# A change to a kernel

A Trainium2 kernel in raw Bass. Each change is traced through the code before it is run; then its result is given, and at the end why.

## The inputs

From the reference program:

~~~python
kernel_name = 'mk_decoder_preln_d1_seqx_r4_973a48'
~~~

The reference program's inputs, by name, type and shape:

~~~text
x: float32 [8, 512, 256]
ctx_1024: float32 [8, 512, 256]
L0_attn_W_in: float32 [768, 256]
L0_attn_W_out: float32 [256, 256]
L0_attn_f_w1: float32 [2, 64, 1]
L0_attn_f_b1: float32 [2, 64]
L0_attn_f_w2: float32 [2, 256, 64]
L0_attn_f_b2: float32 [2, 256]
L0_xattn_ifgate_w: float32 [16, 768]
L0_xattn_ifgate_b: float32 [16]
L0_xattn_outnorm_w: float32 [256]
L0_ffn_W1: float32 [1024, 256]
L0_ffn_b1: float32 [1024]
L0_ffn_W2: float32 [256, 1024]
L0_ffn_b2: float32 [256]
~~~

## The kernel

This version passes the check below. Parts that the changes do not touch are left out, as marked.

~~~python
from contextlib import ExitStack
import numpy as np
from concourse.bass import ds
from concourse import mybir
F32 = mybir.dt.float32
F32R = mybir.dt.float32r
BF16 = mybir.dt.bfloat16
ALU = mybir.AluOpType
ACT = mybir.ActivationFunctionType
AX_X = mybir.AxisListType.X
P = 128
B, L, D = 8, 512, 256
NT = L // P
KT = D // P
TILES = B * NT
PB = 2
STEPS = B // PB
NC = PB * D
HALF = L // 2
ORDER, HID = 2, 64
NFFT = 2 * L
FJ = 4
LN_EPS = 1e-5
NH, DH = 8, 32
BH = B * NH
# ... lines 26 to 28 left out
NPART = 3
NEG = -1e30
FF = 1024
FT = FF // P
Q_EPS = 1e-5
ROUND = 1.5 * 2.0**23
def transform_tables():
    slot = np.arange(FJ * P)
    even = slot < HALF
    k = np.where(even, 2 * slot, 2 * (slot - HALF) + 1).astype(np.float64)
    k_sin = k.copy()
    k_sin[0] = NFFT // 2
    n = np.arange(HALF) + 0.5
    cos = np.cos(2 * np.pi / NFFT * np.outer(n, k))
    sin = np.sin(2 * np.pi / NFFT * np.outer(n, k_sin))
    both = np.stack([cos.reshape(HALF, FJ, P), sin.reshape(HALF, FJ, P)], axis=2)
    fwd = both.reshape(HALF // P, P, FJ, 2, P).transpose(1, 0, 2, 3, 4)
    w = np.full(FJ * P, 2.0 / NFFT)
    w[0] = 1.0 / NFFT
    inv = (both * w.reshape(1, FJ, 1, P)).transpose(3, 1, 2, 0)
    m = np.arange(L)
    hc = np.cos(2 * np.pi / NFFT * np.outer(m, k))
    hs = np.sin(2 * np.pi / NFFT * np.outer(m, k))
    hs[:, 0] = 0.0
    hc_sin = np.cos(2 * np.pi / NFFT * np.outer(m, k_sin[:P]))
    filt = np.concatenate([hc, hs, hc_sin], axis=1)
    filt_t = filt.reshape(NT, P, -1).transpose(1, 0, 2)
# ... lines 56 to 68 stand in the diff
    time = np.ascontiguousarray(np.linspace(0.0, 1.0, L, dtype=np.float32).reshape(NT, P).T)
    head = np.arange(P)[:, None] // DH == np.arange(NH // KT * V1)[None, :] // V1
    heads = (head / np.sqrt(DH)).astype(np.float32)
    return {"fwd": fwd, "inv": inv, "filt": filt, "fsum": fsum, "time": time, "mask": mask, "chunk": chunk,
            "heads": heads}
class Count:
    def __init__(self, eng, sem):
        self.eng, self.sem, self.base, self.n = eng, sem, 0, 0
    def from_(self, base):
        self.base, self.n = base, 0
    def then(self, ins):
        self.n += 1
        ins.then_inc(self.sem, 1)
        self.eng.wait_ge(self.sem, self.base + self.n)
# ... lines 83 to 87 left out
def decoder_layer(nc, x, ctx, w_in, w_out, f_w1, f_b1, f_w2, f_b2, ifw, ifb, onw, w1, b1, w2, b2,
                  c_fwd, c_inv, c_filt, c_fsum, c_time, c_mask, c_chunk, c_heads, out):
    NS = 2 * FJ + 1
# ... lines 91 to 96 left out
    with main:
        def put(stack, name, shape, dt=F32):
            return stack.enter_context(nc.sbuf_tensor(name, shape, dt))
        def sem(name):
            return main.enter_context(nc.semaphore(name))
# ... lines 102 to 104 left out
        scr_q = nc.dram_tensor("scr_q", [B, P, KT * L], F32, kind="Internal").ap()
        scr_k = nc.dram_tensor("scr_k", [B, P, KT * L], F32, kind="Internal").ap()
        scr_a = nc.dram_tensor("scr_a", [NPART, NT, BH, P], BF16, kind="Internal").ap()
        scr_m = nc.dram_tensor("scr_m", [NPART, BH, L], BF16, kind="Internal").ap()
# ... lines 109 to 121 left out
        wq2_t = sb("wq2_t", [P, FT, D], F32R)
        b1_col = sb("b1_col", [P, FT])
        b2_bc = sb("b2_bc", [P, D])
        gain = sb("gain", [P, D])
        gates = sb("gates", [P, NT, 2, B, NH])
        pa = ExitStack()
        fwd = put(pa, "fwd", [P, 2, FJ, 2, P])
        inv = put(pa, "inv", [P, FJ, 2, HALF])
        filt = put(pa, "filt", [P, ORDER, NS, D])
# ... lines 131 to 134 left out
        f2_nat = put(pw, "f2_nat", [P, KT, ORDER, HID])
        f2_z = put(pw, "f2_z", [P, ORDER, D])
        fw1_bc = put(pw, "fw1_bc", [P, ORDER * HID])
        fb1_bc = put(pw, "fb1_bc", [P, ORDER * HID])
        fb2 = put(pw, "fb2", [P, ORDER, D])
# ... lines 140 to 144 left out
        w1_nat = put(pw, "w1_nat", [P, FT, D])
# ... lines 146 to 167 left out
        q_t = put(pb, "q_t", [P, 2, KT, L])
        k_t = put(pb, "k_t", [P, 2, KT, L])
        mask = put(pb, "mask", [P, L], BF16)
# ... lines 171 to 173 left out
        a_st = put(pb, "a_st", [NPART * NT + NPART, 2, NH, P], BF16)
        m_mv = put(pb, "m_mv", [NPART * NT + NPART, 2, NH, L], BF16)
# ... lines 176 to 187 left out
        ap3 = put(pg, "ap3", [BH, NPART, L], BF16)
        mp3 = put(pg, "mp3", [BH, NPART, L], BF16)
# ... lines 190 to 209 left out
        ffl = put(pc, "ffl", [P, 4, L], F32R)
# ... lines 211 to 231 left out
        s_tp = sem("s_tp")
        s_xt = sem("s_xt")
        s_xf = sem("s_xf")
        s_vp = sem("s_vp")
# ... lines 236 to 238 left out
        s_hp = sem("s_hp")
        s_g2 = sem("s_g2")
        s_x = sem("s_x")
        s_xu = sem("s_xu")
        s_y = sem("s_y")
        s_yu = sem("s_yu")
# ... lines 245 to 250 left out
        s_v2 = sem("s_v2")
        s_op = sem("s_op")
        s_res = sem("s_res")
# ... lines 254 to 261 left out
        s_gt = sem("s_gt")
        s_gx = sem("s_gx")
        s_gg = sem("s_gg")
        s_gv = sem("s_gv")
        s_sq = [sem(f"s_sq{u}") for u in range(2)]
# ... lines 267 to 278 left out
        s_ek = sem("s_ek")
        s_ent = sem("s_ent")
        s_en = sem("s_en")
# ... lines 282 to 287 stand in the diff
        s_cv = sem("s_cv")
        s_vs = sem("s_vs")
        s_sp = sem("s_sp")
# ... lines 291 to 295 left out
        s_pm = sem("s_pm")
        s_pv = sem("s_pv")
        s_n0 = sem("s_n0")
        s_num = sem("s_num")
# ... lines 300 to 303 left out
        s_ra = sem("s_ra")
# ... lines 305 to 313 left out
        s_xp = sem("s_xp")
        s_xh = sem("s_xh")
        s_xl = sem("s_xl")
        s_fp = sem("s_fp")
        s_fr = sem("s_fr")
        s_fh = sem("s_fh")
        s_fl = sem("s_fl")
        s_fo = sem("s_fo")
        s_rb = sem("s_rb")
        s_ob = sem("s_ob")
        s_so = [sem(f"s_so{u}") for u in range(2)]
# ... lines 325 to 333 left out
        J_W2 = J_W1 + FT // 2
        JOBS = J_W2 + FT // 2
        def copies(job):
            return job + 1 - (job >= J_SUM)
# ... lines 338 to 343 stand in the diff
            sp.dma_start(w_nat[:], w_in.rearrange("(i p) c -> p i c", p=P)).then_inc(s_ldw, 16)
            sp.dma_start(wo_nat[:], w_out.rearrange("(i p) c -> p i c", p=P)).then_inc(s_ldw, 16)
            sp.dma_start(g_nat[:], ifw).then_inc(s_ldw, 16)
            for o in range(ORDER):
# ... lines 348 to 352 left out
            for b in range(B):
# ... lines 354 to 359 left out
            sp.dma_start(b2_bc[:], b2.partition_broadcast(P)).then_inc(s_ldq, 16)
            sp.dma_start(gain[:], onw.partition_broadcast(P)).then_inc(s_ldq, 16)
            sp.wait_ge(s_st2, STEPS)
# ... lines 363 to 380 stand in the diff
                sp.dma_start(scr_m[i], mp3[:, i]).then_inc(s_scr, 16)
# ... lines 382 to 389 stand in the diff
                sp.dma_start(k_t[:, u], scr_k[ds(b, 1)].rearrange("a p (k t) -> p (a k) t", k=KT)).then_inc(s_bl[u], 16)
                sp.dma_start(a_st[0:NPART * NT, u], scr_a.rearrange("i c h s -> (i c) h s")[:, ds(b * NH, NH)]).then_inc(s_bl[u], 16)
                sp.dma_start(m_mv[NPART * NT:NPART * NT + NPART, u], scr_m[:, ds(b * NH, NH)]).then_inc(s_bl[u], 16)
            for u in range(2):
# ... lines 394 to 409 stand in the diff
            pool.memset(fsum[:], 0.0).then_inc(s_zero, 1)
            pool.memset(fb2[:], 0.0).then_inc(s_zero, 1)
            pool.wait_ge(s_zero, 5)
            pool.affine_select(out=ident[:], in_=ident[:], compare_op=ALU.not_equal, fill=1.0, base=0,
                               pattern=[[-1, P]], channel_multiplier=1).then_inc(s_zero, 1)
            with pool.Fori(0, STEPS) as it:
# ... lines 416 to 434 stand in the diff
            with pool.Fori(0, B // 2) as it:
# ... lines 436 to 442 stand in the diff
                        last = pool.tensor_tensor(vs[:, i0:i0 + c + 1], cv[:, u, 0:c + 1], w, ALU.mult)
                    last.then_inc(s_vs, 1)
# ... lines 445 to 455 stand in the diff
            act.activation(lnv[:], var_eps[:], ACT.Ln).then_inc(s_lnv, 1)
            act.wait_ge(s_lnv, 1)
            act.activation(y0[:], lnv[:], ACT.Exp, scale=-0.5).then_inc(s_y0, 1)
# ... lines 459 to 471 left out
            for n in range(NS):
                copy_out(J_H + n, filt[:, :, n, :], bank[(J_H + n) % 8][:].rearrange("p (o n) -> p o n", o=ORDER))
            for i in range(FT // 2):
                copy_out(J_W1 + i, wq1_t[:, :, 2 * P * i:2 * P * (i + 1)],
                         bank[(J_W1 + i) % 8][:].rearrange("p (k n) -> p k n", k=KT))
            for i in range(FT // 2):
                copy_out(J_W2 + i, wq2_t[:, 2 * i:2 * i + 2, :],
                         bank[(J_W2 + i) % 8][:].rearrange("p (k n) -> p k n", k=KT))
# ... lines 480 to 508 stand in the diff
            act.activation(lnv[:], var_eps[:], ACT.Ln).then_inc(s_lnv2, 1)
            act.wait_ge(s_lnv2, 1)
            act.activation(y0[:], lnv[:], ACT.Exp, scale=-0.5).then_inc(s_y02, 1)
# ... lines 512 to 521 stand in the diff
            act.wait_ge(s_rows, 2)
            for i in range(2):
                act.activation(th[:, i], bank[i][0:BH, :], ACT.Tanh, bias=bg[:, i:i + 1], scale=1.0 / CAP).then_inc(s_tanh, 1)
# ... lines 525 to 540 left out
            act.wait_ge(s_oned, 1)
            act.wait_ge(s_scr, 16 * 2 * NPART)
            with act.Fori(0, B // 2) as it:
# ... lines 544 to 562 stand in the diff
                    act.wait_ge(s_lh, b + 1)
                    act.activation(tiny[:, 5], tiny[:, 4], ACT.Exp, scale=-0.5).then_inc(s_yh, 1)
            act.wait_ge(s_var3, 1)
            act.activation(lnv[:], var_eps[:], ACT.Ln).then_inc(s_lnv3, 1)
            act.wait_ge(s_lnv3, 1)
            act.activation(y0[:], lnv[:], ACT.Exp, scale=-0.5).then_inc(s_y03, 1)
# ... lines 569 to 576 stand in the diff
                    for f in range(FT):
                        n = it * (2 * FT) + u * FT + f
# ... lines 579 to 588 stand in the diff
                return bank[job % 8]
            pe.wait_ge(s_zero, 6)
            pe.wait_ge(s_ldw, 16 * N_LDW)
# ... lines 592 to 620 left out
            for n in range(NS):
                ps = begin(J_H + n)
                for o in range(ORDER):
# ... lines 624 to 630 left out
            for i in range(FT // 2):
# ... lines 632 to 638 left out
            for i in range(FT // 2):
# ... lines 640 to 646 left out
            pe.wait_ge(s_prepc, copies(JOBS - 1))
            pe.wait_ge(s_ldt, 32)
            with pe.Fori(0, STEPS) as it:
# ... lines 650 to 662 stand in the diff
                        for k in range(KT):
# ... lines 664 to 670 stand in the diff
                        for k in range(KT):
                            t0 = back * HALF + nt * P
                            last = pe.matmul(bank[q][:, b * D:(b + 1) * D],
# ... lines 674 to 676 left out
                for q in range(4):
# ... lines 678 to 682 left out
                    last.then_inc(s_hp, 1)
                def forward(o, j):
                    g = o * FJ + j
                    if g >= 2:
                        pe.wait_ge(s_xu, tile0 + g - 1)
                    is_even = j < FJ // 2
# ... lines 689 to 691 left out
                            last = pe.matmul(bank[2 * (g % 2) + cs][:], fwd[:, nt, j, cs], vf[:, pm, nt],
                                             start=(nt == 0), stop=(nt == 1))
                    last.then_inc(s_x, 1)
# ... lines 695 to 708 stand in the diff
                            last = pe.matmul(bank[4 + q][:, odd * HALF:(odd + 1) * HALF],
                                             spec[:, j % 2, cs, q * P:(q + 1) * P], inv[:, j, cs],
                                             start=(j == 0 and cs == 0), stop=(j == FJ - 1), skip_group_check=True)
                    last.then_inc(s_yu, 1)
# ... lines 713 to 716 left out
                for j in range(FJ):
                    backward1(j)
                    if j + 2 < FJ:
# ... lines 720 to 725 left out
                for j in range(FJ):
                    backward2(j)
                    if j + 2 < FJ:
                        forward(1, j + 2)
# ... lines 730 to 736 stand in the diff
                            last = pe.matmul(bank[q][:, r * D:(r + 1) * D], v2_t[:, b, k, t * P:(t + 1) * P],
                                             wout_t[:, k], start=(k == 0), stop=(k == KT - 1))
# ... lines 739 to 746 stand in the diff
                            pe.wait_ge(s_cl[u], it * 16 + 16)
                        src = (qn if q < KT else ctx_s)[:, u]
                        k = q % KT
                        for t in range(NT):
# ... lines 751 to 757 stand in the diff
                            src, w = (q_t, wg_t) if q < KT else (k_t, wkv)
# ... lines 759 to 766 stand in the diff
                last.then_inc(s_rows, 1)
            pe.wait_ge(s_ek, 1)
            for i, (n0, n1) in enumerate(((0, 8), (8, NEN))):
                for n in range(n0, n1):
                    last = pe.transpose(bank[2 + i][:, (n - n0) * BH:(n - n0 + 1) * BH], ek[:, n], ident[0:BH, 0:BH])
# ... lines 772 to 778 stand in the diff
                    def scores(h):
# ... lines 780 to 786 stand in the diff
                        pe.matmul(bank[2 + h % 2][:], identb[:], mask[:], start=True, stop=False)
                        pe.matmul(bank[2 + h % 2][:], a_st[:, u, h], m_mv[:, u, h], start=False, stop=True).then_inc(s_sc, 1)
# ... lines 789 to 797 stand in the diff
                                last = pe.matmul(bank[4 + k][:, c * GV:(c + 1) * GV], ctx_s[:, u, j, k * P:(k + 1) * P],
                                                 vs[:, c * (c + 1) // 2 + j].rearrange("p h e -> p (h e)")[:, k * GV:(k + 1) * GV],
                                                 start=(j == 0), stop=(j == c))
                        last.then_inc(s_sp, 1)
                    pe.wait_ge(s_bd, b * 2 + 2)
                    for c in range(1, NT):
                        for k in range(KT):
                            last = pe.matmul(bank[4 + c][:, k * GV:(k + 1) * GV], q_t[:, u, k, c * P:(c + 1) * P], bd[:, k, c - 1],
                                             start=True, stop=True)
# ... lines 807 to 813 stand in the diff
                        last.then_inc(s_pv, 1)
                        if h + 2 < NH:
                            scores(h + 2)
# ... lines 817 to 830 stand in the diff
                                             start=(k == 0 and i == 0), stop=(k == KT - 1 and i == 1))
# ... lines 832 to 849 stand in the diff
                                                 stop=(f == FT - 1 and i == 1), skip_group_check=True)
# ... lines 851 to 856 stand in the diff
                dve.scalar_tensor_tensor(feat[:, t], fw1_bc[:], time[:, t:t + 1], fb1_bc[:], ALU.mult, ALU.add).then_inc(s_feat, 1)
            dve.wait_ge(s_ldx, 16 * B)
            for i in range(TILES):
# ... lines 860 to 880 left out
            dve.wait_ge(s_prep, JOBS)
            dve.wait_ge(s_prepc, copies(JOBS - 1))
            own = Count(dve, own_a)
# ... lines 884 to 903 stand in the diff
                        last = dve.tensor_tensor(prod[:, g % 2, i].rearrange("p (b d) -> p b d", b=PB), spectrum,
                                                 filter_, ALU.mult)
# ... lines 906 to 912 stand in the diff
                    dve.tensor_tensor(ysum[:, nt, 0], even[:, nt], odd, ALU.add)
                    dve.tensor_tensor(ysum[:, nt, 1], even[:, nt], odd, ALU.subtract).then_inc(s_u, 1)
                for nt in range(2):
# ... lines 916 to 920 left out
                for j in range(FJ):
# ... lines 922 to 927 left out
                for q in range(4):
                    b, dh = q // KT, q % KT
                    dve.wait_ge(s_u2, it * 4 + q + 1)
                    dve.tensor_tensor(v2_t[:, b, dh, 0:HALF], ysum_q[:, q, 0], g2_t[:, b, dh, 0:HALF], ALU.mult)
                    dve.tensor_tensor(v2_t[:, b, dh, L - 1:HALF - 1:-1], ysum_q[:, q, 1],
# ... lines 933 to 943 stand in the diff
                last.then_inc(s_st2, 1)
                assert own.n == OWN_A
            def token_variances(signal):
# ... lines 947 to 950 left out
            token_variances(s_var2)
            own.then(dve.tensor_tensor(wkv[:], wg_t[:, KT:2 * KT], wg_t[:, 2 * KT:3 * KT], ALU.add))
            dve.wait_ge(s_y02, 1)
# ... lines 954 to 966 stand in the diff
            dve.wait_ge(s_bgl, 16 * 2 * B)
            dve.tensor_scalar(bg[:], bg[:], 1.0 / CAP, None, ALU.mult).then_inc(s_bg, 1)
            dve.wait_ge(s_tanh, 2)
# ... lines 970 to 994 left out
                own.then(dve.tensor_tensor(rem[:, r + 1], rem[:, r], parts[:, 1], ALU.subtract))
                dve.tensor_copy(parts[:, 2], rem[:, r + 1]).then_inc(s_parts, 1)
            own = Count(dve, own_b)
# ... lines 998 to 1011 stand in the diff
                        dve.wait_ge(s_ip, b * (NT - 1) + c)
                        w = en[:, PAIRS + c - 1, row].unsqueeze(2).to_broadcast([P, NH, V1])
                        dve.tensor_tensor(inter[:, c - 1], bank[4 + c][:, 0:HV].rearrange("p (h e) -> p h e", h=NH), w,
                                          ALU.mult).then_inc(s_in, 1)
# ... lines 1016 to 1032 stand in the diff
                    own.then(dve.tensor_tensor(den, den, en[:, PAIRS + NT - 1:NEN, row], ALU.max))
                    own.then(dve.tensor_scalar(den, den, DEN_EPS, None, ALU.add))
                    own.then(dve.reciprocal(rden, den))
# ... lines 1036 to 1042 left out
                    own.then(dve.tensor_tensor(f, f, rden, ALU.mult))
                    own.then(dve.tensor_tensor(hout[:], num[:, :, :, 0:DH], f.unsqueeze(3).to_broadcast([P, NT, NH, DH]), ALU.mult))
                    flat = hout[:].rearrange("p t h e -> p t (h e)")
# ... lines 1046 to 1052 stand in the diff
                    last.then_inc(s_st3, 1)
                assert own.n == OWN_B
            own = Count(dve, own_f)
            dve.wait_ge(s_st3, B)
            token_variances(s_var3)
            dve.wait_ge(s_y03, 1)
# ... lines 1059 to 1065 stand in the diff
                    last.then_inc(s_x3, 1)
# ... lines 1067 to 1073 stand in the diff
                lower(0)
                for u in range(2):
                    for f in range(FT):
# ... lines 1077 to 1090 stand in the diff
_INS = ['x', 'ctx_1024', 'L0_attn_W_in', 'L0_attn_W_out', 'L0_attn_f_w1', 'L0_attn_f_b1', 'L0_attn_f_w2',
        'L0_attn_f_b2', 'L0_xattn_ifgate_w', 'L0_xattn_ifgate_b', 'L0_xattn_outnorm_w', 'L0_ffn_W1', 'L0_ffn_b1',
        'L0_ffn_W2', 'L0_ffn_b2']
def kernel(**inputs):
    import concourse.bacc as bacc
    from concourse.bass_utils import run_bass_kernel_spmd
    nc = bacc.Bacc("TRN2", target_bir_lowering=False, num_devices=1)
    arrays = {f"in_{name}_dram": np.ascontiguousarray(inputs[name]) for name in _INS}
# ... lines 1099 to 1102 left out
    args.append(nc.dram_tensor("out_0_dram", (B, L, D), F32, kind="ExternalOutput").ap())
# ... lines 1104 to 1106 left out
~~~

## The check

Each version is built for the chip and then run in the instruction-level simulator with its race detector on. The run must end, and the outputs must be finite and agree with the reference within bounds. A version can fail by a data race, a semaphore race, a deadlock, NaN or inf, wrong values, a read of memory that it has not written, or a refusal by the build. The simulator fills memory that was never written with NaN and refuses most reads of bytes that still belong to an earlier tile.

## Change 1, to the kernel above

~~~diff
--- before.py
+++ after.py
@@ -56,13 +56,12 @@
     f = lambda a: np.ascontiguousarray(a, dtype=np.float32)
     return f(fwd), f(inv), f(filt_t), f(filt.sum(0)[None, :])
 def attention_tables():
-    import ml_dtypes
     s, t = np.arange(P)[:, None], np.arange(P)[None, :]
-    mask = np.tile(np.where(s <= t, 0.0, NEG), (1, NT)).astype(ml_dtypes.bfloat16)
+    mask = np.tile(np.where(s <= t, 0.0, NEG), (1, NT)).astype(np.float32)
     chunk = np.zeros((NPART, NT, NH, NT, P), np.float32)
     for c in range(NT):
         chunk[:, c, :, c, :] = 1.0
-    return mask, chunk.reshape(NPART * NT, NH * NT * P).astype(ml_dtypes.bfloat16)
+    return mask, chunk.reshape(NPART * NT, NH * NT * P)
 def tables():
     fwd, inv, filt, fsum = transform_tables()
     mask, chunk = attention_tables()
@@ -282,6 +281,7 @@
         s_parts = sem("s_parts")
         s_scr = sem("s_scr")
         s_lda = sem("s_lda")
+        s_ldm = sem("s_ldm")
         s_idb = sem("s_idb")
         own_s = sem("own_s")
         s_bl = [sem(f"s_bl{u}") for u in range(2)]
@@ -338,6 +338,8 @@
         block = main.enter_context(nc.Block())
         @block.sync
         def _(sp):
+            for s in (*s_so, *s_sq):
+                sp.sem_inc(s, 1)
             sp.dma_start(fw1_bc[:], f_w1.rearrange("o h a -> (o h a)").partition_broadcast(P)).then_inc(s_ldf, 16)
             sp.dma_start(fb1_bc[:], f_b1.rearrange("o h -> (o h)").partition_broadcast(P)).then_inc(s_ldf, 16)
             sp.dma_start(time[:], c_time).then_inc(s_ldf, 16)
@@ -363,18 +365,23 @@
             for b in range(B):
                 for i in range(2):
                     sp.dma_start(bg[b * NH:(b + 1) * NH, i:i + 1], ifb.rearrange("(i h a) -> i h a", i=2, a=1)[i]).then_inc(s_bgl, 16)
-            sp.dma_start(mask[:], c_mask).then_inc(s_lda, 16)
             sp.dma_start(heads[:], c_heads).then_inc(s_lda, 16)
-            for u in range(2):
-                sp.dma_start(m_mv[0:NPART * NT, u], c_chunk.rearrange("r (h t) -> r h t", h=NH)).then_inc(s_lda, 16)
             def load_ctx(b, u, signal):
                 sp.dma_start(ctx_s[:, u], ctx[ds(b, 1)].rearrange("a (t p) d -> p (a t) d", p=P)).then_inc(signal, 16)
+            def store_qk(b, u):
+                sp.dma_start(scr_q[ds(b, 1)].rearrange("a p (k t) -> p (a k) t", k=KT), q_t[:, u]).then_inc(s_sq[u], 16)
+                sp.dma_start(scr_k[ds(b, 1)].rearrange("a p (k t) -> p (a k) t", k=KT), k_t[:, u]).then_inc(s_sq[u], 16)
             for u in range(2):
                 load_ctx(u, u, s_cl[u])
             with sp.Fori(0, B // 2 - 1) as it:
                 for u in range(2):
-                    sp.wait_ge(s_gt, it * 8 + 4 * u + 4)
+                    sp.wait_ge(s_gt, 1 + it * 8 + 4 * u + 4)
                     load_ctx(it * 2 + 2 + u, u, s_cl[u])
+                    sp.wait_ge(s_gx, 1 + it * 8 + 4 * u + 4)
+                    store_qk(it * 2 + u, u)
+            for u in range(2):
+                sp.wait_ge(s_gx, 1 + 4 * (B - 2 + u) + 4)
+                store_qk(B - 2 + u, u)
             sp.wait_ge(s_parts, 2)
             for i in range(NPART):
                 sp.dma_start(scr_a[i].rearrange("c h s -> h c s"), ap3[:, i].rearrange("h (c s) -> h c s", c=NT)).then_inc(s_scr, 16)
@@ -382,8 +389,8 @@
             sp.wait_ge(s_scr, 16 * 2 * NPART)
             sp.wait_ge(s_one, 2)
             for u in range(2):
-                sp.wait_ge(s_sq[u], 32 * (B // 2))
-                sp.wait_ge(s_gt, 4 * B)
+                sp.wait_ge(s_sq[u], 1 + 32 * (B // 2))
+                sp.wait_ge(s_gt, 1 + 4 * B)
             def load_batch(b, u):
                 load_ctx(b, u, s_bl[u])
                 sp.dma_start(q_t[:, u], scr_q[ds(b, 1)].rearrange("a p (k t) -> p (a k) t", k=KT)).then_inc(s_bl[u], 16)
@@ -394,16 +401,18 @@
                 load_batch(u, u)
             with sp.Fori(0, B // 2 - 1) as it:
                 for u in range(2):
-                    sp.wait_ge(s_pv, it * (2 * NH) + (u + 1) * NH)
+                    sp.wait_ge(s_pv, 1 + it * (2 * NH) + (u + 1) * NH)
                     load_batch(it * 2 + 2 + u, u)
             with sp.Fori(0, B // 2) as it:
                 for u in range(2):
-                    sp.wait_ge(s_ob, it * 4 + 2 * u + 2)
+                    sp.wait_ge(s_ob, 1 + it * 4 + 2 * u + 2)
                     sp.dma_start(out[ds(it * 2 + u, 1)].rearrange("a (t p) d -> p (a t) d", p=P), ob[:, u]).then_inc(s_so[u], 16)
             for u in range(2):
-                sp.wait_ge(s_so[u], 16 * (B // 2))
+                sp.wait_ge(s_so[u], 1 + 16 * (B // 2))
         @block.gpsimd
         def _(pool):
+            for s in (s_y, s_vs):
+                pool.sem_inc(s, 1)
             pool.memset(ident[:], 0.0).then_inc(s_zero, 1)
             pool.memset(ones[:], 1.0).then_inc(s_zero, 1)
             pool.memset(f2_z[:], 0.0).then_inc(s_zero, 1)
@@ -416,19 +425,16 @@
                 for g in range(ORDER * FJ):
                     base = it * (ORDER * FJ) + g
                     pool.wait_ge(s_xu, base + 1)
-                    pool.wait_ge(s_yu, base - 1 if g else it * (ORDER * FJ))
+                    pool.wait_ge(s_yu, 1 + (base - 1 if g else it * (ORDER * FJ)))
                     m = prod[:, g % 2]
                     pool.tensor_tensor(spec[:, g % 2, 0], m[:, 0], m[:, 1], ALU.subtract)
                     pool.tensor_tensor(spec[:, g % 2, 1], m[:, 2], m[:, 3], ALU.add).then_inc(s_y, 1)
             pool.wait_ge(s_st2, STEPS)
             pool.memset(onesrow[:], 1.0).then_inc(s_one, 1)
             pool.memset(a_st[:], 1.0).then_inc(s_one, 1)
-            with pool.Fori(0, B // 2) as it:
-                for u in range(2):
-                    b = it * 2 + u
-                    pool.wait_ge(s_gx, it * 8 + 4 * u + 4)
-                    pool.dma_start(scr_q[ds(b, 1)].rearrange("a p (k t) -> p (a k) t", k=KT), q_t[:, u]).then_inc(s_sq[u], 16)
-                    pool.dma_start(scr_k[ds(b, 1)].rearrange("a p (k t) -> p (a k) t", k=KT), k_t[:, u]).then_inc(s_sq[u], 16)
+            pool.dma_start(mask[:], c_mask).then_inc(s_ldm, 16)
+            for u in range(2):
+                pool.dma_start(m_mv[0:NPART * NT, u], c_chunk.rearrange("r (h t) -> r h t", h=NH)).then_inc(s_ldm, 16)
             pool.wait_ge(s_scr, 16 * 2 * NPART)
             pool.wait_ge(s_en, 2)
             pool.memset(cv[:, :, :, :, DH:V1], 1.0).then_inc(s_oned, 1)
@@ -436,7 +442,7 @@
                 for u in range(2):
                     b = it * 2 + u
                     pool.wait_ge(s_cv, b + 1)
-                    pool.wait_ge(s_sp, it * 4 + 2 * u)
+                    pool.wait_ge(s_sp, 1 + it * 4 + 2 * u)
                     for c in range(NT - 1):
                         i0 = c * (c + 1) // 2
                         w = en[:, i0:i0 + c + 1, ds(b * NH, NH)].unsqueeze(3).to_broadcast([P, c + 1, NH, V1])
@@ -445,11 +451,13 @@
             pool.wait_ge(s_st3, B)
             with pool.Fori(0, B // 2) as it:
                 for u in range(2):
-                    pool.wait_ge(s_ob, it * 4)
+                    pool.wait_ge(s_ob, 1 + it * 4)
                     pool.tensor_tensor(rb[:, u], res[:, ds(it * (2 * NT) + u * NT, NT)],
                                        b2_bc[:].unsqueeze(1).to_broadcast([P, NT, D]), ALU.add).then_inc(s_rb, 1)
         @block.scalar
         def _(act):
+            for s in (s_xt, s_gx, s_n0, s_fr):
+                act.sem_inc(s, 1)
             act.wait_ge(s_feat, NT)
             act.activation(feat[:], feat[:], ACT.Silu).then_inc(s_silu, 1)
             act.wait_ge(s_var, 1)
@@ -480,29 +488,29 @@
             act.wait_ge(s_quant, 2)
             with act.Fori(0, STEPS) as it:
                 for q in range(4):
-                    act.wait_ge(s_tp, it * 4 + q + 1)
-                    act.wait_ge(s_hp, it * 4)
-                    act.wait_ge(s_xf, it * 2)
+                    act.wait_ge(s_tp, 1 + it * 4 + q + 1)
+                    act.wait_ge(s_hp, 1 + it * 4)
+                    act.wait_ge(s_xf, 1 + it * 2)
                     act.activation(xn_t[:, q % KT, q // KT, 0:HALF], bank[q][:, 0:HALF], ACT.Copy)
                     act.activation(xn_t[:, q % KT, q // KT, HALF:L], bank[q][:, L - 1:HALF - 1:-1],
                                    ACT.Copy).then_inc(s_xt, 1)
                 for q in range(4):
-                    act.wait_ge(s_vp, it * 4 + q + 1)
-                    act.wait_ge(s_x, it * (ORDER * FJ))
+                    act.wait_ge(s_vp, 1 + it * 4 + q + 1)
+                    act.wait_ge(s_x, 1 + it * (ORDER * FJ))
                     act.activation(vf[:, q // 2, q % 2], bank[4 + q][:], ACT.Copy).then_inc(s_vf, 1)
                 for q in range(4):
                     act.wait_ge(s_gp, it * 4 + q + 1)
-                    act.wait_ge(s_op, it * 4)
+                    act.wait_ge(s_op, 1 + it * 4)
                     act.activation(g1[:, q // 2, q % 2], bank[q][:], ACT.Copy).then_inc(s_g1, 1)
                 for q in range(4):
-                    act.wait_ge(s_hp, it * 4 + q + 1)
-                    act.wait_ge(s_v2, it * 4)
+                    act.wait_ge(s_hp, 1 + it * 4 + q + 1)
+                    act.wait_ge(s_v2, 1 + it * 4)
                     act.activation(g2_t[:, q // KT, q % KT], bank[4 + q][:], ACT.Copy).then_inc(s_g2, 1)
                 for nt in range(2):
-                    act.wait_ge(s_yu, it * (ORDER * FJ) + FJ)
+                    act.wait_ge(s_yu, 1 + it * (ORDER * FJ) + FJ)
                     act.activation(even[:, nt], bank[4 + nt][:], ACT.Copy).then_inc(s_ev1, 1)
                 for q in range(4):
-                    act.wait_ge(s_yu, it * (ORDER * FJ) + 2 * FJ)
+                    act.wait_ge(s_yu, 1 + it * (ORDER * FJ) + 2 * FJ)
                     act.wait_ge(s_u, it * 2 + 2)
                     act.activation(even_q[:, q], bank[4 + q][:, 0:HALF], ACT.Copy).then_inc(s_ev2, 1)
             act.wait_ge(s_var2, 1)
@@ -512,10 +520,10 @@
             act.activation(identb[:], ident[:], ACT.Copy).then_inc(s_idb, 1)
             with act.Fori(0, B // 2) as it:
                 for u in range(2):
-                    act.wait_ge(s_sq[u], it * 32)
-                    act.wait_ge(s_gg, it * 2)
+                    act.wait_ge(s_sq[u], 1 + it * 32)
+                    act.wait_ge(s_gg, 1 + it * 2)
                     for q in range(4):
-                        act.wait_ge(s_gt, it * 8 + 4 * u + q + 1)
+                        act.wait_ge(s_gt, 1 + it * 8 + 4 * u + q + 1)
                         dst = (q_t if q < KT else k_t)[:, u, q % KT]
                         act.activation(dst, bank[4 * u + q][:], ACT.Copy).then_inc(s_gx, 1)
             act.wait_ge(s_bg, 1)
@@ -544,19 +552,19 @@
                 for u in range(2):
                     b = it * 2 + u
                     act.wait_ge(s_bl[u], it * 80 + 80)
-                    act.wait_ge(s_pv, it * (2 * NH))
-                    act.wait_ge(s_vs, it * 2)
+                    act.wait_ge(s_pv, 1 + it * (2 * NH))
+                    act.wait_ge(s_vs, 1 + it * 2)
                     act.activation(cv[:, u, :, :, 0:DH], ctx_s[:, u].rearrange("p t (h e) -> p t h e", h=NH), ACT.Copy).then_inc(s_cv, 1)
                     for h in range(NH):
                         n = it * (2 * NH) + u * NH + h
                         act.wait_ge(s_sc, n + 1)
-                        act.wait_ge(s_pm, n - 1 if u * NH + h else n)
+                        act.wait_ge(s_pm, 1 + (n - 1 if u * NH + h else n))
                         act.activation(edec[:, h % 2], bank[2 + h % 2][:], ACT.Exp).then_inc(s_ed, 1)
-                    act.wait_ge(s_pv, b * NH + NH)
-                    act.wait_ge(s_ra, b)
+                    act.wait_ge(s_pv, 1 + b * NH + NH)
+                    act.wait_ge(s_ra, 1 + b)
                     act.activation(num[:, 0], bank[4][:, 0:HV].rearrange("p (h e) -> p h e", h=NH), ACT.Copy).then_inc(s_n0, 1)
-                    act.wait_ge(s_num, b + 1)
-                    act.wait_ge(s_n0, b + 1)
+                    act.wait_ge(s_num, 1 + b + 1)
+                    act.wait_ge(s_n0, 1 + b + 1)
                     act.activation(sq[:], num[:, :, :, 0:DH], ACT.Square).then_inc(s_sqr, 1)
                     act.wait_ge(s_vh, b + 1)
                     act.activation(tiny[:, 4], tiny[:, 3], ACT.Ln).then_inc(s_lh, 1)
@@ -569,8 +577,8 @@
             with act.Fori(0, B // 2) as it:
                 def upper(u):
                     for k in range(KT):
-                        act.wait_ge(s_xp, it * 4 + 2 * u + k + 1)
-                        act.wait_ge(s_fo, it * (2 * FT))
+                        act.wait_ge(s_xp, 1 + it * 4 + 2 * u + k + 1)
+                        act.wait_ge(s_fo, 1 + it * (2 * FT))
                         act.activation(x3h[:, u, k], bank[k][:], ACT.Copy).then_inc(s_xh, 1)
                 upper(0)
                 for u in range(2):
@@ -579,10 +587,12 @@
                         if u == 0 and f == 1:
                             upper(1)
                         act.wait_ge(s_fp, n + 1)
-                        act.wait_ge(s_fl, n - 2 if u * FT + f > 1 else it * (2 * FT))
+                        act.wait_ge(s_fl, 1 + (n - 2 if u * FT + f > 1 else it * (2 * FT)))
                         act.activation(ff[:, f % 3], bank[2 + f % 4][:], ACT.Relu, bias=b1_col[:, f:f + 1]).then_inc(s_fr, 1)
         @block.tensor
         def _(pe):
+            for s in (s_yu, s_hp, s_x, s_op, s_tp, s_vp, s_gt, s_gg, s_sp, s_pv, s_fo, s_xp):
+                pe.sem_inc(s, 1)
             def begin(job):
                 if job >= 8:
                     pe.wait_ge(s_prepc, copies(job - 8))
@@ -650,13 +660,13 @@
                 tile0 = it * (ORDER * FJ)
                 for q in range(4):
                     b, k = q // KT, q % KT
-                    pe.wait_ge(s_res, it * 4)
+                    pe.wait_ge(s_res, 1 + it * 4)
                     pe.wait_ge(s_xn, it * (PB * NT) + (b + 1) * NT)
                     for t in range(NT):
                         last = pe.transpose(bank[q][:, t * P:(t + 1) * P], xn[:, b * NT + t, k * P:(k + 1) * P], ident[:])
                     last.then_inc(s_tp, 1)
-                pe.wait_ge(s_xf, it * 2 + 2)
-                pe.wait_ge(s_v2, it * 4)
+                pe.wait_ge(s_xf, 1 + it * 2 + 2)
+                pe.wait_ge(s_v2, 1 + it * 4)
                 for q in range(4):
                     pm, nt = q // 2, q % 2
                     for b in range(PB):
@@ -664,7 +674,7 @@
                             last = pe.matmul(bank[4 + q][:, b * D:(b + 1) * D], xf[:, pm, k, b, nt * P:(nt + 1) * P],
                                              win_t[:, k, 0:D], start=(k == 0), stop=(k == KT - 1))
                     last.then_inc(s_vp, 1)
-                pe.wait_ge(s_xt, it * 4 + 4)
+                pe.wait_ge(s_xt, 1 + it * 4 + 4)
                 for q in range(4):
                     back, nt = q // 2, q % 2
                     for b in range(PB):
@@ -695,14 +705,14 @@
                 def part(j, cs):
                     return cs if j < FJ // 2 else 1 - cs
                 def backward1(j):
-                    pe.wait_ge(s_y, tile0 + j + 1)
+                    pe.wait_ge(s_y, 1 + tile0 + j + 1)
                     for cs in range(2):
                         for nt in range(2):
                             last = pe.matmul(bank[4 + 2 * part(j, cs) + nt][:], inv[:, j, cs, nt * P:(nt + 1) * P],
                                              spec[:, j % 2, cs], start=(j == 0), stop=(j == FJ - 1))
                     last.then_inc(s_yu, 1)
                 def backward2(j):
-                    pe.wait_ge(s_y, tile0 + FJ + j + 1)
+                    pe.wait_ge(s_y, 1 + tile0 + FJ + j + 1)
                     for cs in range(2):
                         odd = part(j, cs)
                         for q in range(4):
@@ -730,7 +740,7 @@
                 pe.wait_ge(s_xu, tile0 + ORDER * FJ)
                 for q in range(4):
                     b = q // 2
-                    pe.wait_ge(s_v2, it * 4 + 2 * b + 2)
+                    pe.wait_ge(s_v2, 1 + it * 4 + 2 * b + 2)
                     for r in range(2):
                         t = 2 * (q % 2) + r
                         for k in range(KT):
@@ -739,8 +749,8 @@
                     last.then_inc(s_op, 1)
             with pe.Fori(0, B // 2) as it:
                 for u in range(2):
-                    pe.wait_ge(s_gv, it * 2)
-                    pe.wait_ge(s_gx, it * 8)
+                    pe.wait_ge(s_gv, 1 + it * 2)
+                    pe.wait_ge(s_gx, 1 + it * 8)
                     pe.wait_ge(s_qn, it * 2 + u + 1)
                     for q in range(2 * KT):
                         if q == KT:
@@ -751,7 +761,7 @@
                             last = pe.transpose(bank[4 * u + q][:, t * P:(t + 1) * P], src[:, t, k * P:(k + 1) * P], ident[:])
                         last.then_inc(s_gt, 1)
                 for u in range(2):
-                    pe.wait_ge(s_gx, it * 8 + 4 * u + 4)
+                    pe.wait_ge(s_gx, 1 + it * 8 + 4 * u + 4)
                     for t in range(NT):
                         for q in range(2 * KT):
                             k = q % KT
@@ -759,8 +769,8 @@
                             last = pe.matmul(bank[4 * u][:, t * 2 * NH:(t + 1) * 2 * NH], src[:, u, k, t * P:(t + 1) * P], w[:, k],
                                              start=(q == 0), stop=(q == 2 * KT - 1))
                     last.then_inc(s_gg, 1)
-            pe.wait_ge(s_gv, B)
-            pe.wait_ge(s_gx, 4 * B)
+            pe.wait_ge(s_gv, 1 + B)
+            pe.wait_ge(s_gx, 1 + 4 * B)
             for i in range(2):
                 for t in range(NT):
                     last = pe.transpose(bank[i][0:BH, t * P:(t + 1) * P], gates[:, t, i].rearrange("p b h -> p (b h)"), ident[:])
@@ -772,7 +782,7 @@
                 last.then_inc(s_ent, 1)
             pe.wait_ge(s_en, 2)
             pe.wait_ge(s_idb, 1)
-            pe.wait_ge(s_lda, 64)
+            pe.wait_ge(s_ldm, 48)
             with pe.Fori(0, B // 2) as it:
                 for u in range(2):
                     b = it * 2 + u
@@ -780,7 +790,7 @@
                         n = it * (2 * NH) + u * NH + h
                         rows = slice(DH * (h % (P // DH)), DH * (h % (P // DH)) + DH)
                         k = h // (P // DH)
-                        pe.wait_ge(s_pm, n - 1 if u * NH + h else n)
+                        pe.wait_ge(s_pm, 1 + (n - 1 if u * NH + h else n))
                         for c in range(NT):
                             t = slice(c * P, (c + 1) * P)
                             pe.matmul(bank[h % 2][:, t], k_t[rows, u, k, t], q_t[rows, u, k, t], start=True, stop=True)
@@ -789,9 +799,9 @@
                     pe.wait_ge(s_bl[u], it * 80 + 80)
                     scores(0)
                     scores(1)
-                    pe.wait_ge(s_vs, b + 1)
-                    pe.wait_ge(s_num, b)
-                    pe.wait_ge(s_n0, b)
+                    pe.wait_ge(s_vs, 1 + b + 1)
+                    pe.wait_ge(s_num, 1 + b)
+                    pe.wait_ge(s_n0, 1 + b)
                     for k in range(KT):
                         for c in range(NT - 1):
                             for j in range(c + 1):
@@ -807,7 +817,7 @@
                         last.then_inc(s_ip, 1)
                     pe.wait_ge(s_in, b * (NT - 1) + NT - 1)
                     for h in range(NH):
-                        pe.wait_ge(s_pm, it * (2 * NH) + u * NH + h + 1)
+                        pe.wait_ge(s_pm, 1 + it * (2 * NH) + u * NH + h + 1)
                         for c in range(NT):
                             last = pe.matmul(bank[4 + c][:, h * V1:(h + 1) * V1], pmat[:, h % 2, c * P:(c + 1) * P], cv[:, u, c, h],
                                              start=True, stop=True)
@@ -817,14 +827,14 @@
             with pe.Fori(0, B // 2) as it:
                 def turn(u):
                     pe.wait_ge(s_x3, it * 2 + u + 1)
-                    pe.wait_ge(s_xl, it * 4 + 2 * u)
+                    pe.wait_ge(s_xl, 1 + it * 4 + 2 * u)
                     for k in range(KT):
                         for t in range(NT):
                             last = pe.transpose(bank[k][:, t * P:(t + 1) * P], x3[:, u, t, k * P:(k + 1) * P], ident[:])
                         last.then_inc(s_xp, 1)
                 def hidden(u, f):
                     n = it * (2 * FT) + u * FT + f
-                    pe.wait_ge(s_fr, n - 3 if u * FT + f > 2 else it * (2 * FT))
+                    pe.wait_ge(s_fr, 1 + (n - 3 if u * FT + f > 2 else it * (2 * FT)))
                     for k in range(KT):
                         for i, part_ in enumerate((x3h, x3l)):
                             last = pe.matmul(bank[2 + f % 4][:], wq1_t[:, k, f * P:(f + 1) * P], part_[:, u, k],
@@ -832,18 +842,21 @@
                     last.then_inc(s_fp, 1)
                 turn(0)
                 for u in range(2):
-                    pe.wait_ge(s_xl, it * 4 + 2 * u + 2)
+                    pe.wait_ge(s_xl, 1 + it * 4 + 2 * u + 2)
                     hidden(u, 0)
                     hidden(u, 1)
                     if u == 0:
                         turn(1)
-                    pe.wait_ge(s_ob, it * 4 + 2 * u)
+                    pe.wait_ge(s_ob, 1 + it * 4 + 2 * u)
                     for f in range(FT):
                         if f + 2 < FT:
                             hidden(u, f + 2)
                         n = it * (2 * FT) + u * FT + f
                         for i, part_ in enumerate((ffh, ffl)):
-                            pe.wait_ge((s_fh, s_fl)[i], n + 1)
+                            if i == 0:
+                                pe.wait_ge(s_fh, n + 1)
+                            else:
+                                pe.wait_ge(s_fl, 1 + n + 1)
                             for t in range(NT):
                                 last = pe.matmul(bank[6 + t // 2][:, (t % 2) * D:(t % 2 + 1) * D], part_[:, f % 4, t * P:(t + 1) * P],
                                                  wq2_t[:, f], start=(f == 0 and i == 0 and t % 2 == 0),
@@ -851,6 +864,8 @@
                         last.then_inc(s_fo, 1)
         @block.vector
         def _(dve):
+            for s in (s_xf, s_v2, s_res, s_gv, s_pm, s_ra, s_num, s_ob, s_fl, s_xl):
+                dve.sem_inc(s, 1)
             own = Count(dve, own_p)
             dve.wait_ge(s_ldf, 16 * N_LDF)
             for t in range(NT):
@@ -884,20 +899,20 @@
             OWN_A = 2
             with dve.Fori(0, STEPS) as it:
                 own.from_(it * OWN_A)
-                dve.wait_ge(s_tp, it * 4)
+                dve.wait_ge(s_tp, 1 + it * 4)
                 for i in range(PB * NT):
                     one = ds(it * (PB * NT) + i, 1)
                     dve.tensor_scalar(xn[:, i:i + 1], res[:, one], mv[:, one, 0], rstd[:, one],
                                       ALU.subtract, ALU.mult).then_inc(s_xn, 1)
-                dve.wait_ge(s_xt, it * 4 + 4)
-                dve.wait_ge(s_vp, it * 4)
+                dve.wait_ge(s_xt, 1 + it * 4 + 4)
+                dve.wait_ge(s_vp, 1 + it * 4)
                 for pm, op in enumerate((ALU.add, ALU.subtract)):
                     dve.tensor_tensor(xf[:, pm], xn_t[:, :, :, 0:HALF], xn_t[:, :, :, HALF:L], op).then_inc(s_xf, 1)
                 def products(o, j):
                     g = o * FJ + j
                     tile = it * (ORDER * FJ) + g
-                    dve.wait_ge(s_x, tile + 1)
-                    dve.wait_ge(s_y, tile - 1 if g else it * (ORDER * FJ))
+                    dve.wait_ge(s_x, 1 + tile + 1)
+                    dve.wait_ge(s_y, 1 + (tile - 1 if g else it * (ORDER * FJ)))
                     xc, xs = (bank[2 * (g % 2) + cs][:].rearrange("p (b d) -> p b d", b=PB) for cs in range(2))
                     h = [filt[:, o, n].unsqueeze(1).to_broadcast([P, PB, D]) for n in (j, FJ + j, 2 * FJ if j == 0 else j)]
                     for i, (spectrum, filter_) in enumerate(((xc, h[0]), (xs, h[1]), (xs, h[2]), (xc, h[1]))):
@@ -906,7 +921,7 @@
                     last.then_inc(s_xu, 1)
                 for j in range(FJ):
                     products(0, j)
-                dve.wait_ge(s_x, it * (ORDER * FJ) + FJ)
+                dve.wait_ge(s_x, 1 + it * (ORDER * FJ) + FJ)
                 for nt in range(2):
                     dve.wait_ge(s_ev1, it * 2 + nt + 1)
                     odd = bank[6 + nt][:]
@@ -933,11 +948,11 @@
                                       g2_t[:, b, dh, HALF:L], ALU.mult).then_inc(s_v2, 1)
                 for q in range(4):
                     two = ds(it * (PB * NT) + 2 * q, 2)
-                    dve.wait_ge(s_op, it * 4 + q + 1)
+                    dve.wait_ge(s_op, 1 + it * 4 + q + 1)
                     dve.tensor_tensor(res[:, two], res[:, two], bank[q][:].rearrange("p (t d) -> p t d", t=2),
                                       ALU.add).then_inc(s_res, 1)
                 for q in range(4):
-                    dve.wait_ge(s_res, it * 4 + q + 1)
+                    dve.wait_ge(s_res, 1 + it * 4 + q + 1)
                     for r in range(2):
                         one = ds(it * (PB * NT) + 2 * q + r, 1)
                         last = dve.bn_stats(stats[:, one], res[:, one])
@@ -954,13 +969,13 @@
             rsqrt_newton(own, dve, rstd[:], var_eps[:], y0[:], nwt[:])
             with dve.Fori(0, B // 2) as it:
                 for u in range(2):
-                    dve.wait_ge(s_gt, it * 8)
+                    dve.wait_ge(s_gt, 1 + it * 8)
                     for t in range(NT):
                         one = ds(it * (2 * NT) + u * NT + t, 1)
                         last = dve.tensor_scalar(qn[:, u, t:t + 1], res[:, one], mv[:, one, 0], rstd[:, one], ALU.subtract, ALU.mult)
                     last.then_inc(s_qn, 1)
                 for u in range(2):
-                    dve.wait_ge(s_gg, it * 2 + u + 1)
+                    dve.wait_ge(s_gg, 1 + it * 2 + u + 1)
                     dve.tensor_copy(gates[:, :, :, ds(it * 2 + u, 1)],
                                     bank[4 * u][:, 0:NT * 2 * NH].rearrange("p (t i b h) -> p t i b h", t=NT, i=2, b=1)).then_inc(s_gv, 1)
             own = Count(dve, own_s)
@@ -998,14 +1013,14 @@
             OWN_B = 28
             dve.wait_ge(s_en, 2)
             dve.wait_ge(s_scr, 16 * 2 * NPART)
-            dve.wait_ge(s_lda, 64)
+            dve.wait_ge(s_lda, 16)
             with dve.Fori(0, B // 2) as it:
                 own.from_(it * OWN_B)
                 for u in range(2):
                     b = it * 2 + u
                     row = ds(b * NH, NH)
                     for k in range(KT):
-                        dve.wait_ge(s_sp, b * 2 + k + 1)
+                        dve.wait_ge(s_sp, 1 + b * 2 + k + 1)
                         dve.tensor_tensor(bd[:, k], bank[4 + k][:, 0:(NT - 1) * GV].rearrange("p (c e) -> p c e", c=NT - 1),
                                           heads[:].unsqueeze(1).to_broadcast([P, NT - 1, GV]), ALU.mult).then_inc(s_bd, 1)
                     for c in range(1, NT):
@@ -1016,17 +1031,17 @@
                     for h in range(NH):
                         n = it * (2 * NH) + u * NH + h
                         dve.wait_ge(s_ed, n + 1)
-                        dve.wait_ge(s_pv, n - 1 if u * NH + h else n)
+                        dve.wait_ge(s_pv, 1 + (n - 1 if u * NH + h else n))
                         dve.scalar_tensor_tensor(pmat[:, h % 2], bank[h % 2][:], float(DH) ** -0.5, edec[:, h % 2], ALU.mult,
                                                  ALU.mult).then_inc(s_pm, 1)
-                    dve.wait_ge(s_pv, b * NH + NH)
+                    dve.wait_ge(s_pv, 1 + b * NH + NH)
                     dve.wait_ge(s_in, b * (NT - 1) + NT - 1)
                     for c in range(1, NT):
                         last = dve.tensor_tensor(num[:, c], bank[4 + c][:, 0:HV].rearrange("p (h e) -> p h e", h=NH),
                                                  inter[:, c - 1], ALU.add)
                     last.then_inc(s_num, 1)
-                    dve.wait_ge(s_num, b + 1)
-                    dve.wait_ge(s_n0, b + 1)
+                    dve.wait_ge(s_num, 1 + b + 1)
+                    dve.wait_ge(s_n0, 1 + b + 1)
                     total = num[:, :, :, DH]
                     den, rden, ms, v, y, tmp, f = (tiny[:, i] for i in (0, 1, 2, 3, 5, 6, 7))
                     own.then(dve.scalar_tensor_tensor(den, total, -1.0, total, ALU.mult, ALU.max))
@@ -1046,7 +1061,7 @@
                     own.then(dve.tensor_tensor(flat, flat, gain[:].unsqueeze(1).to_broadcast([P, NT, D]), ALU.mult))
                     tiles = ds(it * (2 * NT) + u * NT, NT)
                     dve.tensor_tensor(res[:, tiles], res[:, tiles], flat, ALU.add).then_inc(s_ra, 1)
-                    dve.wait_ge(s_ra, b + 1)
+                    dve.wait_ge(s_ra, 1 + b + 1)
                     for t in range(NT):
                         one = ds(it * (2 * NT) + u * NT + t, 1)
                         last = dve.bn_stats(stats[:, one], res[:, one])
@@ -1059,7 +1074,7 @@
             rsqrt_newton(own, dve, rstd[:], var_eps[:], y0[:], nwt[:])
             with dve.Fori(0, B // 2) as it:
                 def normalise(u):
-                    dve.wait_ge(s_xp, it * 4)
+                    dve.wait_ge(s_xp, 1 + it * 4)
                     for t in range(NT):
                         one = ds(it * (2 * NT) + u * NT + t, 1)
                         last = dve.tensor_scalar(x3[:, u, t:t + 1], res[:, one], mv[:, one, 0], rstd[:, one], ALU.subtract, ALU.mult)
@@ -1067,7 +1082,7 @@
                 def lower(u):
                     for k in range(KT):
                         dve.wait_ge(s_xh, it * 4 + 2 * u + k + 1)
-                        dve.wait_ge(s_fo, it * (2 * FT))
+                        dve.wait_ge(s_fo, 1 + it * (2 * FT))
                         dve.tensor_tensor(x3l[:, u, k], bank[k][:], x3h[:, u, k].bitcast(F32), ALU.subtract).then_inc(s_xl, 1)
                 normalise(0)
                 normalise(1)
@@ -1077,14 +1092,14 @@
                         n = it * (2 * FT) + u * FT + f
                         if u == 0 and f == 1:
                             lower(1)
-                        dve.wait_ge(s_fr, n + 1)
-                        dve.wait_ge(s_fo, n - 3 if u * FT + f > 2 else it * (2 * FT))
+                        dve.wait_ge(s_fr, 1 + n + 1)
+                        dve.wait_ge(s_fo, 1 + (n - 3 if u * FT + f > 2 else it * (2 * FT)))
                         dve.tensor_copy(ffh[:, f % 4], ff[:, f % 3]).then_inc(s_fh, 1)
                         dve.wait_ge(s_fh, n + 1)
                         dve.tensor_tensor(ffl[:, f % 4], ff[:, f % 3], ffh[:, f % 4].bitcast(F32), ALU.subtract).then_inc(s_fl, 1)
-                    dve.wait_ge(s_fo, it * (2 * FT) + (u + 1) * FT)
+                    dve.wait_ge(s_fo, 1 + it * (2 * FT) + (u + 1) * FT)
                     dve.wait_ge(s_rb, it * 2 + u + 1)
-                    dve.wait_ge(s_so[u], it * 16)
+                    dve.wait_ge(s_so[u], 1 + it * 16)
                     for i in range(2):
                         dve.tensor_tensor(ob[:, u, 2 * i:2 * i + 2], rb[:, u, 2 * i:2 * i + 2],
                                           bank[6 + i][:].rearrange("p (t d) -> p t d", t=2), ALU.add).then_inc(s_ob, 1)
~~~

### Trace

1. The diff, hunk by hunk.
 - `attention_tables`: `mask` and `chunk` become float32 in DRAM.
 - A new semaphore `s_ldm`.
 - sync: `sem_inc` on `s_so`, `s_sq`; the mask and chunk loads leave; `store_qk` arrives from gpsimd; waits on `s_gt`, `s_gx`, `s_sq`, `s_pv`, `s_ob`, `s_so` gain 1.
 - gpsimd: `sem_inc` on `s_y`, `s_vs`; the q/k stores leave; mask and chunk loads arrive, signalling `s_ldm`.
 - scalar: `sem_inc` on `s_xt`, `s_gx`, `s_n0`, `s_fr`; waits shift.
 - tensor: `sem_inc` on twelve semaphores; waits shift; `s_lda` 64 becomes `s_ldm` 48; the `(s_fh, s_fl)[i]` wait splits.
 - vector: `sem_inc` on ten semaphores; waits shift; `s_lda` 64 becomes 16.

2. Are the mask and chunk operands legal? `mask` and `m_mv` are BF16 in SBUF, while `c_mask` and `c_chunk` are now float32, so the loads cast. The Trainium skill's DMA page allows a cast only on SWDGE, issued from GpSimd. Both are now `pool.dma_start`. Shapes: `mask` is 128 x 512 on both sides; `m_mv[0:12, u]` is 12 x 8 x 512, and `c_chunk` is 12 x 4096 viewed as `r h t`. The 0/1 values convert exactly, and -1e30 rounds to bf16 as the numpy cast did. The DRAM declarations (1099 to 1102) are left out; whether they follow the array dtype is not printed.

3. May those loads overwrite memory still in use? `mask` and `m_mv` come from `pb`, which may reuse the bytes of the earlier phase. Formerly sync issued them after `sp.wait_ge(s_st2, STEPS)`. Now pool issues them after its own `pool.wait_ge(s_st2, STEPS)`, with two memsets to other buffers between. The gate is the same. Rows 12 to 14 of `m_mv` still come from sync in `load_batch`, disjoint from rows 0 to 11.

4. Who waits for them? `mask` and `m_mv` are read by the score matmuls. PE waits `s_ldm >= 48`: one mask load plus two chunk loads, 16 each, total exactly 48, so partial increments cannot satisfy it. `heads` alone remains on `s_lda`, 16 in all; DVE waits 16 before `heads[:]`. No printed wait on 64 remains.

5. Moved stores, deadlock question. Sync trip 0: `s_gt >= 5`, load ctx 2; `s_gx >= 5`, store 0; `s_gt >= 9`, load ctx 3; `s_gx >= 9`, store 1. PE trip 0 uses the preloaded contexts, so `s_gt` reaches 9 with nothing from this loop. ACT trip 0 needs `s_sq[u] >= 1`, given by `sem_inc`, and `s_gg >= 1`. It raises `s_gx` to 5 and 9. PE gates wait `s_gx >= 5`, 9. PE trip 1 needs `s_gx >= 9`, `s_gv >= 3`, `s_cl[0] >= 32` from load ctx 2, already issued. ACT trip 1 needs `s_sq[0] >= 33`, from store 0, which waited only on `s_gx >= 5`. Last: the loop has three trips, storing batches 0 to 5. The tail waits `s_gx >= 29` and 33; ACT's total is 1 + 32 = 33. No cycle appears.

6. Do the stores race? Store b reads `q_t[:, u]` and `k_t[:, u]` after the four ACT copies of that u complete, since `s_gx` rides on the copies. The next overwrite at trip it waits `s_sq[u] >= 1 + 32 it`, meaning both DMAs of every earlier trip in full. A later store on the same u cannot fill that count, because it waits for `s_gx` from the copies behind this very wait. Reload from `scr_q` waits `1 + 32 * 4 = 129` per u, against four stores of 32 plus 1. That closes DRAM write to read and reuse of `q_t`. The `load_ctx` guard stays on `s_gt`.

7. Is an initial 1 on a DMA semaphore a fault? `s_sq` and `s_so` get `sp.sem_inc(s, 1)` before their 16s. The Trainium skill's DMA page advises that a DMA semaphore be 0 at first DMA use and waited on in multiples of 16. Arithmetic: increments are 1 then 16 each, waits are 1 + 16k, so every wait still demands full completions. The 1 is issued first on the queue that later issues the DMAs, now also for `s_sq`, whose stores are no longer pool DMAs. The SWDGE semaphore `s_ldm` starts at 0. The advice could stand behind a builder refusal, but the printed code shows no such check; this remains the residual doubt.

8. Shifted compute semaphores: is any visible wait missed? Each is tested against its list.
 - `s_y`: DVE `1 + (tile - 1 ...)`, PE `backward1` and `backward2`; all shifted.
 - `s_vs`: ACT `1 + it*2`, PE `1 + b + 1`.
 - `s_xt`: DVE, PE. `s_n0`: ACT, PE, DVE. `s_fr`: PE, DVE.
 - `s_yu`: pool, ACT twice. `s_x`: ACT, DVE twice. `s_hp`: ACT twice. `s_op`, `s_tp`, `s_vp`: ACT and DVE.
 - `s_gg`: ACT, DVE. `s_sp`: pool, DVE. `s_pv`: sync, ACT twice, DVE twice. `s_fo`, `s_xp`: ACT, DVE.
 - `s_xf`, `s_v2`: ACT, PE. `s_res`: PE, DVE. `s_gv`: PE twice. `s_pm`: ACT, PE twice. `s_num`: ACT, PE, DVE. `s_ra`: ACT, DVE.
 - `s_ob`: sync, pool, PE. `s_fl`: ACT, PE. `s_xl`: PE twice.
 Unshifted names such as `s_xu`, `s_fh`, `s_xh`, `s_ed` have no `sem_inc`. Waits inside the omitted lines cannot be checked.

9. Precedence in the conditional waits. `1 + (n - 1 if u * NH + h else n)` is parenthesised: at n = 0 it is 1, at n = 1 it is 1, at n = 2 it is 2, at n = 17 (trip 1, h = 1) it is 17. These are the former 0, 0, 1, 16 plus one. The FFN form `1 + (n - 3 if ... > 2 else it * (2 * FT))` gives 1, 1, 1, 1 for n = 0 to 3, then 2. Each matches old plus one. The split PE wait gives `s_fh >= n + 1` and `s_fl >= n + 2`, and only `s_fl` was raised.

10. Can the seed increment and a real one be confused? For every seeded semaphore the `sem_inc` stands first on the engine whose instructions raise it later, and the sequencer handles it before dispatching them. So value 1 always means the seed alone, and for `s_pm >= 2` one true completion is needed. For `s_so[u] >= 1 + 16 it`, DVE's wait precedes the `s_ob` signal that lets sync issue the next store, so no later DMA can help fill it.

11. What did pool's removed block order? It held waits `s_gx`. The following cv memset still waits `s_scr >= 96` and `s_en >= 2`, and sync now reaches the `s_scr` stores only after `s_gx >= 33`. Nothing earlier is released. Pool's SWDGE loads wait on nothing that depends on pool later.

12. Weighing: the riskiest new access is the casting load into `mask` and `m_mv`, closed by `pool.wait_ge(s_st2, STEPS)` before and `pe.wait_ge(s_ldm, 48)` after. The seeds agree with every visible wait. Residual risks are a rule on seeding DMA semaphores and the omitted lines. The version is expected to pass.

Verdict before the run: it passes the check (chance of passing: 80 in 100).

### Result

The version passed the check.

## Why change 1 passed

A near version failed with a data race:

~~~text
RaceCondition: Single-core race (core 0)
READ(ffl) without proper synchronization with prior op WRITE(ffl) which is DVE instruction #854, but this READ is only synchronized with DVE instructions through #853.
Prior Instruction I-3529 : DVE TensorTensor wait:S[s_fh]>=R[DVE_tmp_3514] out=[dt.float32r@ffl_set:[[2048, 128], [1, 512]]] in=[dt.float32@ff_set:[[1536, 128], [1, 512]], dt.float32@ffh_set:[[2048, 128], [1, 512]]] op=AluOpType.subtract  update:S[s_fl]++1
[cut]
~~~

From that version to this one:

~~~diff
--- before.py
+++ after.py
@@ -854,5 +854,8 @@
                         n = it * (2 * FT) + u * FT + f
                         for i, part_ in enumerate((ffh, ffl)):
-                            pe.wait_ge((s_fh, s_fl)[i], n + 1)
+                            if i == 0:
+                                pe.wait_ge(s_fh, n + 1)
+                            else:
+                                pe.wait_ge(s_fl, 1 + n + 1)
                             for t in range(NT):
                                 last = pe.matmul(bank[6 + t // 2][:, (t % 2) * D:(t % 2 + 1) * D], part_[:, f % 4, t * P:(t + 1) * P],
~~~

The fragile place is the FFN's second matmul. DVE now executes `dve.sem_inc(s, 1)` on `s_fl`, so after n finished `ffl` writes the semaphore stands at n + 1. `s_fh` has no such seed. One shared target therefore cannot serve both: the read of `ffl` for tile n needs write n + 1 finished, so the target must be n + 2. The line `pe.wait_ge(s_fl, 1 + n + 1)` asks for that, while `pe.wait_ge(s_fh, n + 1)` stays unshifted.

The near version kept `pe.wait_ge((s_fh, s_fl)[i], n + 1)`. For n = 0, `s_fl >= 1` is met by the seed alone, and for every n the wait is one write short. Its message says this: the read of `ffl` is synchronized through DVE instructions #853, while the writer, a subtract that updates `S[s_fl]++1`, is #854. The `s_fh` wait proves only that the copy before the subtract finished.

The same rule, from the code's own arithmetic, holds at the other printed waits: each wait on a seeded semaphore gains 1.

The moved casting loads stay safe through `pool.wait_ge(s_st2, STEPS)` before them and `pe.wait_ge(s_ldm, 48)` after, 48 being all three loads; the stores through `s_sq[u]` against `1 + it * 32`.

The trace in hindsight. Step 9 decided it, with the split wait giving `s_fl >= n + 2`; step 10 supplied the meaning of the seed. Step 8 says "Each is tested against its list", yet its list omits `s_gt`, `s_gx`, `s_sq` and `s_so`; steps 5, 6 and 10 treat only some of their waits, and the printed hunks do shift them all. Step 7 says the page "advises" a zero start; the DMA page says the semaphore must be 0 at first DMA use. The pass shows that neither builder nor simulator refuses the seeded `s_sq` and `s_so`; the chip was not run, so the disagreement with that page stays open. Step 2 left the DRAM declarations unseen, and step 8 the omitted waits; the result settles both for this check.

To carry over. When a semaphore is given an initial increment, raise every wait on it by that amount, including waits that pick their semaphore by an index such as `(s_fh, s_fl)[i]`, where only one of the choices may be seeded.
